# A change to a kernel

A Trainium2 kernel in Tile for eight cores. Each change is traced through the code before it is run; then its result is given, and at the end why.

## The inputs

From the reference program:

~~~python
kernel_name = 'mk_conv_preact_d2_conv_nhwc256_r2_291665'
_drawn_inputs = setup_float32
def setup_float32(seed: int=0):
    np.random.seed(seed)
    _w = jnp.asarray
    def _rec_inputs():
        import jax
        import jax.numpy as jnp
        _gk = jax.random.key(0)
        x = 7.22e-05 + 1 * jax.random.normal(jax.random.fold_in(_gk, 1), (32, 32, 32, 128), jnp.float32)
        return x
    x = _rec_inputs()
    def _L0_conv_setup():
        import jax, jax.numpy as jnp
        import numpy as np
        B, V, H, CIN, S = (32, 32, 32, 128, 128)
        key = jax.random.key(0)
        k1, k2 = jax.random.split(key)
        x = jax.random.normal(k1, (B, V, H, CIN), dtype=jnp.float32)
        accumulators = jax.random.uniform(k2, (V, H, CIN, S), dtype=jnp.float32, minval=0.1, maxval=1.1)
        return {'x': x, 'accumulators': accumulators}
    _L0_conv_all = _L0_conv_setup()
    _L0_conv_in = {k: v for k, v in _L0_conv_all.items() if k in ('accumulators',)}
    del _L0_conv_all
    def _L1_conv_setup():
        import jax, jax.numpy as jnp
        import numpy as np
        NEG_SLOPE = 0.01
        LN_EPS = 1e-05
        L2_EPS = 1e-12
        key = jax.random.key(0)
        ks = jax.random.split(key, 8)
        B, T, N, C = (16, 32, 32, 128)
        local_feat = jax.random.normal(ks[0], (B, T, N, C), dtype=jnp.float32)
        global_feat = jax.random.normal(ks[1], (B, C), dtype=jnp.float32)
        pos = jax.random.normal(ks[2], (B, T * N, 3), dtype=jnp.float32)
        adj_w = jax.random.normal(ks[3], (C, C), dtype=jnp.float32) * (1.0 / np.sqrt(C))
        affine_w = jax.random.normal(ks[4], (C, C), dtype=jnp.float32) * np.sqrt(2.0 / C)
        affine_b = jnp.zeros((C,), dtype=jnp.float32)
        ln_g = jnp.ones((C,), dtype=jnp.float32)
        ln_b = jnp.zeros((C,), dtype=jnp.float32)
        return {'local_feat': local_feat, 'global_feat': global_feat, 'pos': pos, 'adj_w': adj_w, 'affine_w': affine_w, 'affine_b': affine_b, 'ln_g': ln_g, 'ln_b': ln_b}
    _L1_conv_all = _L1_conv_setup()
    _L1_conv_in = {k: v for k, v in _L1_conv_all.items() if k in ('global_feat', 'pos', 'adj_w', 'affine_w', 'affine_b', 'ln_g', 'ln_b')}
    del _L1_conv_all
    return {'x': x, 'L0_conv_accumulators': _L0_conv_in['accumulators'], 'L1_conv_global_feat': _L1_conv_in['global_feat'], 'L1_conv_pos': _L1_conv_in['pos'], 'L1_conv_adj_w': _L1_conv_in['adj_w'], 'L1_conv_affine_w': _L1_conv_in['affine_w'], 'L1_conv_affine_b': _L1_conv_in['affine_b'], 'L1_conv_ln_g': _L1_conv_in['ln_g'], 'L1_conv_ln_b': _L1_conv_in['ln_b']}
def setup_float32(seed=0):
    import zlib
    import numpy as np
    out = dict(_drawn_inputs(seed))
    spreads = {'L1_conv_affine_b': (0.0, 0.1), 'L1_conv_ln_g': (1.0, 0.2), 'L1_conv_ln_b': (0.0, 0.1)}
    factors = {}
    for name, (base, spread) in spreads.items():
        noise = np.random.default_rng([zlib.crc32(name.encode()), seed]).standard_normal(out[name].shape)
        drawn = base * np.exp(spread * noise) if base else spread * noise
        out[name] = jnp.asarray(drawn.astype(out[name].dtype))
    for name, factor in factors.items():
        out[name] = (out[name] * factor).astype(out[name].dtype)
    return out
def setup_inputs():
    return {k: jnp.asarray(v).astype(jnp.bfloat16) for k, v in setup_float32(0).items()}
~~~

## The kernel

This version passes the check below. Parts that the changes do not touch are left out, as marked.

~~~python
import numpy as np
from concourse import mybir
import concourse.bass as bass
from concourse.libnrt import PhysicalAddress
from concourse.replica_groups import get_dma_mask_from_physical, logical_to_physical_core_id
BF = mybir.dt.bfloat16
F = mybir.dt.float32
ALU = mybir.AluOpType
ACT = mybir.ActivationFunctionType
AX = mybir.AxisListType
ENG = mybir.EngineType
G8 = [list(range(8))]
RB = 14.667662567
CB = 2.0 ** -8
LN2 = 0.6931471805599453
def input_shard_spec():
    a = ("core_a", "core_b", "hbm")
    return {
        "x": (None, a, None, None),
        "L0_conv_accumulators": (a, None, None, None),
    }
def kernel(tc, ins, outs):
# ... lines 23 to 30 left out
    with es:
        const = es.enter_context(tc.sbuf_pool(name="const", bufs=1))
        main = es.enter_context(tc.sbuf_pool(name="main", bufs=1))
        work = es.enter_context(tc.sbuf_pool(name="work", bufs=2))
        gpool = es.enter_context(tc.sbuf_pool(name="gpool", bufs=3))
        epool = es.enter_context(tc.sbuf_pool(name="epool", bufs=4))
        dpool = es.enter_context(tc.tile_pool(name="dpool", bufs=1, space=bass.MemoryType.DRAM))
        xt = main.tile([128, 32, 128], BF, name="xt")
# ... lines 39 to 42 left out
        acc = [main.tile([128, 4, 4, 256], BF, name="acc%d" % i) for i in range(4)]
        W = const.tile([128, 128], BF, name="W")
        Aw = const.tile([128, 128], BF, name="Aw")
        vecs = const.tile([128, 3, 128], BF, name="vecs")
        bcol = const.tile([128, 1], BF, name="bcol")
        nc.sync.dma_start(out=bcol[:], in_=ins["L1_conv_affine_b"][:].rearrange("(d o) -> d o", o=1))
        nc.sync.dma_start(out=W[:], in_=ins["L1_conv_adj_w"][:, :])
        nc.sync.dma_start(out=Aw[:], in_=ins["L1_conv_affine_w"][:, :])
        for i, n in enumerate(("L1_conv_ln_g", "L1_conv_ln_b")):
            nc.sync.dma_start(out=vecs[:, i + 1, :], in_=ins[n][:].partition_broadcast(128))
        def load_acc(i, v):
            return nc.sync.dma_start(out=acc[i][:, v], in_=accv[:, v, 4 * i:4 * i + 4])
        for v in range(4):
            load_acc(0, v)
        def block_ones(t, cols, step_p, step_c, width, val):
            nc.gpsimd.memset(t, val)
            nc.gpsimd.affine_select(out=t, in_=t, compare_op=ALU.is_ge, fill=0.0, base=0,
                                    pattern=[[-step_c, cols]], channel_multiplier=step_p)
            nc.gpsimd.affine_select(out=t, in_=t, compare_op=ALU.is_ge, fill=0.0, base=width - 1,
                                    pattern=[[step_c, cols]], channel_multiplier=-step_p)
        bsel = const.tile([128, 32], BF, name="bsel")
        block_ones(bsel[:], 32, 1, 4, 4, 2.0 ** -12)
        ident = const.tile([128, 128], BF, name="ident")
# ... lines 66 to 68 left out
        bselT = const.tile([32, 128], F, name="bselT")
# ... lines 70 to 74 left out
        cen = const.tile([128, 128], BF, name="cen")
# ... lines 76 to 78 left out
        gavg = const.tile([128, 32, 4], F, name="gavg")
# ... lines 80 to 84 left out
        onesf = const.tile([128, 1], F, name="onesf")
        nc.gpsimd.memset(onesf[:], 1.0)
        ones = const.tile([128, 1], BF, name="ones")
        nc.gpsimd.memset(ones[:], 1.0)
        epsb = const.tile([128, 1], F, name="epsb")
        nc.gpsimd.memset(epsb[:], 1e-5)
        rnb = const.tile([128, 1], F, name="rnb")
        rnbx = const.tile([128, 1], F, name="rnbx")
        nc.gpsimd.memset(rnbx[:], RB)
        sb_ = const.tile([128, 1], F, name="sb_")
        nc.gpsimd.memset(sb_[:], -12 * LN2)
        esel = const.tile([128, 32, 64], BF, name="esel")
        nid = const.tile([128, 32], BF, name="nid")
        nc.gpsimd.tensor_scalar(nid[:], ident[:, 0:32], -1.0, None, op0=ALU.mult)
        nc.gpsimd.tensor_copy(esel[:], nid[:].rearrange("p (h o) -> p h o", o=1).broadcast_to([128, 32, 64]))
        e_t = [main.tile([128, 4, 4, 33], BF, name="e%d" % i) for i in range(3)]
        for t in e_t:
            nc.gpsimd.memset(t[:, :, :, 32:33], 1.0)
        rhs2 = const.tile([128, 256], BF, name="rhs2")
        bcB = const.tile([128, 4, 128], BF, name="bcB")
        hs = [main.tile([128, 8, 128], BF, name="hs%d" % i) for i in range(2)]
        cb = const.tile([128, 1], F, name="cb")
        nc.gpsimd.memset(cb[:], CB)
        zt = const.tile([128, 128], BF, name="zt")
        nc.vector.memset(zt[:], 0.0)
        def warm(pool, n, **kw):
            d = pool.tile([128, 512], F, name="warm", **kw)
            for _ in range(n):
                nc.tensor.matmul(d[:], lhsT=zt[:, 0:128], rhs=zt.rearrange("p (o f) -> p o f", o=1).broadcast_to([128, 4, 128]), start=True, stop=True, skip_group_check=True)
        mxs = [const.tile([128, 128], BF, name="mx%d" % i) for i in range(2)]
        mTs = [const.tile([128, 128], BF, name="mT%d" % i) for i in range(2)]
        for t in mxs:
            nc.gpsimd.memset(t[:], 0.0)
        MR = [slice(0, 8), slice(8, 32)]
        x2 = main.tile([128, 32, 128], BF, name="x2")
        xs = x2
        def xs_scale(ch, a=0, b=8):
            sl = slice(8 * ch + a, 8 * ch + b)
            nc.vector.tensor_tensor(xs[:, sl, :], xt[:, sl, :], ssx[:, 0:1, :].broadcast_to([128, b - a, 128]), op=ALU.mult)
        def xs_shift(ch, a=0, b=8):
            sl = slice(8 * ch + a, 8 * ch + b)
            nc.vector.tensor_tensor(xs[:, sl, :], xs[:, sl, :], ssx[:, 1:2, :].broadcast_to([128, b - a, 128]), op=ALU.add)
        ps0 = ExitStack()
        ps = ps0.enter_context(tc.psum_pool(name="psL0", bufs=2))
        flag = const.tile([1, 1], mybir.dt.int32, name="flag")
        wr = const.tile([128, 1], F, name="wr")
        def bound():
            sb = [const.tile([128, 128], BF, name="wm%d" % i) for i in range(2)]
            prev = W
            for i in range(3):
                wp = ps.tile([128, 128], F, name="wp%d" % i, tag="pt")
                nc.tensor.matmul(wp[:], lhsT=prev[:], rhs=prev[:], start=True, stop=True)
                if i < 2:
                    nc.vector.tensor_scalar(sb[i][:], wp[:], 1e4, -1e4, op0=ALU.min, op1=ALU.max)
                    prev = sb[i]
            ws = const.tile([128, 128], F, name="ws")
            nc.scalar.activation(ws[:], wp[:], ACT.Square, accum_out=wr[:])
        def bound_flag():
            wt = ps.tile([128, 1], F, name="wt", tag="pt")
            nc.tensor.matmul(wt[:], lhsT=onesf[:].broadcast_to([128, 128]), rhs=wr[:], start=True, stop=True)
            nc.vector.tensor_scalar(flag[:], wt[0:1, :], 2.4 ** 16, None, op0=ALU.is_le)
            nc.vector.tensor_scalar(rnb[:], wt[:], 2.4 ** 16, RB + 40.0, op0=ALU.is_le, op1=ALU.mult)
            nc.vector.tensor_scalar(rnb[:], rnb[:], -40.0, None, op0=ALU.add)
        def weights():
            wc = ps.tile([128, 2, 512], F, name="wc", tag="pt")
            nc.tensor.matmul(wc[:, 0, 0:128], lhsT=Aw[:], rhs=cen[:], start=True, stop=True)
            nc.tensor.matmul(wc[:, 1, 0:128], lhsT=bcol[:].broadcast_to([128, 128]), rhs=cen[:], start=True, stop=True)
            nc.scalar.copy(rhs2[:, 0:128], wc[:, 0, 0:128])
            nc.scalar.activation(bcB[:, 0, :], wc[:, 1, 0:128], ACT.Identity, bias=cb[:])
            for i in range(1, 4):
                nc.gpsimd.tensor_copy(bcB[:, i, :], bcB[:, 0, :])
            nc.gpsimd.tensor_copy(rhs2[:, 128:256], W[:])
        with tc.manual_schedule(engines={ENG.PE, ENG.DVE}):
            warm(ps, 6, tag="yp")
            s1 = ps.tile([32, 2, 128], F, name="s1", tag="R")
            s2 = ps.tile([32, 2, 128], F, name="s2", tag="R")
            xm = main.tile([128, 32, 32], BF, name="xm")
# ... lines 162 to 172 left out
            for k in range(2):
                xk = xt[:, 16 * k:16 * k + 16, :].rearrange("p h (g i) -> p (h g) i", i=4)
                xmk = xm1[:, 16 * k:16 * k + 16].rearrange("p h g i -> p (h g) i")
                nc.vector.tensor_tensor(xmk, xk[:, :, 0:2], xk[:, :, 2:4], op=ALU.max)
            st = const.tile([32, 64], F, name="st")
            nc.vector.tensor_reduce(st[:, 0:32], s1[:, 0].rearrange("b (g i) -> b g i", i=4), axis=AX.X, op=ALU.add)
# ... lines 179 to 182 left out
            sg = const.tile([32, 8, 64], F, name="sg")
            with tc.collective(replica_groups=G8, shared_outs=[sg[:]], sems=1) as cc:
                inc = cc.remote_dma_broadcast_einops(sg[:], st[:], remote_sem=cc.sems[0], repeat="R p f -> S p R f")
                cc.wait_inc(cc.sems[0], inc, acquire=[sg[:]])
            def xm_(k):
                xmk = xm1[:, 16 * k:16 * k + 16].rearrange("p h g i -> p (h g) i")
                nc.vector.tensor_tensor(xm[:, 16 * k:16 * k + 16].rearrange("p h g -> p (h g)"), xmk[:, :, 0], xmk[:, :, 1], op=ALU.max)
            mv = const.tile([32, 64], F, name="mv")
            red = nc.vector.tensor_reduce(mv[:], sg.rearrange("b r f -> b f r"), axis=AX.X, op=ALU.add)
            ss = const.tile([32, 64], F, name="ss")
            tmp = const.tile([32, 32], F, name="tmp")
            nc.vector.tensor_tensor(tmp[:], mv[:, 0:32], mv[:, 0:32], op=ALU.mult)
            nc.vector.tensor_tensor(tmp[:], mv[:, 32:64], tmp[:], op=ALU.subtract)
            nc.vector.tensor_scalar(tmp[:], tmp[:], 0.0, 1e-5, op0=ALU.max, op1=ALU.add)
            nc.scalar.activation(tmp[:], tmp[:], ACT.Ln)
            nc.scalar.activation(ss[:, 0:32], tmp[:], ACT.Exp, scale=-0.5)
            xm_(0)
            nc.vector.scalar_tensor_tensor(ss[:, 32:64], mv[:, 0:32], -1.0, ss[:, 0:32], op0=ALU.mult, op1=ALU.mult)
            sse = ps.tile([128, 64], F, name="sse", tag="yp")
            nc.tensor.matmul(sse[:], lhsT=bselT[:], rhs=ss[:], start=True, stop=True)
            xm_(1)
            for k in range(4, 16):
                d = load_acc(k // 4, k % 4)
                tc.add_manual_dep(d.ins, red.ins.name, mybir.DependencyInfo(mybir.DependencyClass.Sync, mybir.DependencyReason.DATA))
            warm(ps, 4, tag="pt")
            ssc = const.tile([128, 2, 32], BF, name="ssc")
            nc.vector.tensor_copy(ssc[:], sse.rearrange("p (t g) -> p t g", t=2))
            ssx = const.tile([128, 2, 128], BF, name="ssx")
            def m_norm(i, eng, t):
                x_ = xm[:, MR[i], :]
                n = MR[i].stop - MR[i].start
                eng.tensor_tensor(x_, x_, ssc[:, t:t + 1, :].broadcast_to([128, n, 32]), op=(ALU.mult, ALU.add)[t])
            def m_max(i):
                nc.vector.tensor_reduce(mxs[i][:, MR[i]], xm[:, MR[i], :], axis=AX.X, op=ALU.max)
                mtp = ps.tile([128, 128], BF, name="mtp%d" % i, tag="R")
                nc.tensor.transpose(mtp[:], mxs[i][:], ident[:])
                return mtp
# ... lines 220 to 230 left out
        Y = main.tile([128, 4, 8, 128], BF, name="Y")
        x1 = [main.tile([128, 8, 128], BF, name="x1_%d" % i) for i in range(4)]
        bst = main.tile([128, 4, 4, 6], F, name="bst")
        def bn(b, ch):
            nc.vector.bn_stats(bst[:, b, ch, :], Y[:, ch].rearrange("p r (b f) -> p r b f", b=4)[:, :, b, :])
        with tc.collective(replica_groups=G8, shared_outs=[Y[:]], sems=4) as cc, ps0:
            def l0_exp(u):
                ch, u2 = divmod(u, 2)
                et = e_t[u % 3]
                yp = ps.tile([128, 2, 2, 128], F, name="yp")
# ... lines 241 to 249 left out
            def l0_out(u):
                ch, u2 = divmod(u, 2)
                et = e_t[u % 3]
                pt = ps.tile([128, 2, 512], F, name="pt")
# ... lines 254 to 262 left out
                R = ps.tile([128, 4, 128], F, name="R")
# ... lines 264 to 267 left out
                L = work.tile([128, 4, 4, 33], F, name="L")
                nc.scalar.activation(L.rearrange("p (q a) v b -> p a q (v b)", a=2), pt[:, :, 0:264].rearrange("p a (q f) -> p a q f", q=2), ACT.Ln)
                T = work.tile([128, 4, 4, 32], F, name="T")
# ... lines 271 to 273 left out
                nc.vector.tensor_tensor(xo, T[:], R.rearrange("p h (b v) -> p h v b", v=4), op=ALU.add)
                if u2 == 1:
                    inc = cc.remote_dma_broadcast_einops(Y[:, ch], x1[ch][:], remote_sem=cc.sems[ch], rearrange="R P S F -> S P R F")
                    incs.append(inc)
            incs = []
            def arrived(ch):
                cc.wait_inc(cc.sems[ch], incs[ch], acquire=[Y[:, ch]])
            with tc.manual_schedule(engines={ENG.PE, ENG.DVE}):
                xs_scale(0, 4, 8)
                xs_shift(0, 4, 8)
                l0_exp(0)
                l0_exp(1)
                warm(ps, 4, tag="pt")
                mtp = m_max(1)
                xs_scale(1)
                nc.vector.tensor_copy(mTs[1][:], mtp[:])
                xs_shift(1)
                xs_scale(2)
                xs_shift(2)
                for u in range(8):
                    if 0 < u < 7:
                        l0_exp(u + 1)
                    l0_out(u)
                    if u == 1:
                        xs_scale(3)
                        xs_shift(3)
                    if u == 0:
                        bound_flag()
                    if u == 3:
                        arrived(0)
                        for b in range(4):
                            bn(b, 0)
                    if u == 4:
                        arrived(1)
                        bn(0, 1)
                        bn(1, 1)
                warm(ps, 15, tag="yp")
                arrived(2)
                bn(0, 2)
                bn(1, 2)
                for b in (2, 3):
                    bn(b, 1)
                bn(2, 2)
                arrived(3)
                bn(0, 3)
        gat = [[(main.tile([128, 8, w], BF, name="gat%d_%d" % (i, c)), c) for c in range(0, 512, w)] for i, w in enumerate([512] * 5 + [256] * 3)]
        gats = [t[:] for l in gat for t, _ in l]
        obs = [main.tile([128, 4, 128], BF, name="ob%d" % i) for i in range(8)]
        gm = const.tile([128, 4, 4], F, name="gm")
        m2 = const.tile([128, 4, 2], F, name="m2")
        bag = const.tile([128, 4, 2], F, name="bag")
        nmr = const.tile([128, 4], F, name="nmr")
        with tc.collective(replica_groups=G8, shared_outs=gats, sems=13) as cc, \
                tc.psum_pool(name="psS", bufs=3, reuse_waits="tile") as psS, \
                tc.psum_pool(name="psU", bufs=2, reuse_waits="tile") as psU, \
                tc.psum_pool(name="psM", bufs=3, reuse_waits="tile") as psM:
            def gn_a(b0, b1):
                n = b1 - b0
                for b in range(b0, b1):
                    nc.vector.bn_aggr(bag[:, b], bst[:, b])
                a = slice(b0, b1)
                if n == 1:
                    nc.vector.scalar_tensor_tensor(bag[:, b0, 1:2], bag[:, b0, 0:1], bag[:, b0, 0:1], bag[:, b0, 1:2], op0=ALU.mult, op1=ALU.add)
                else:
                    nc.vector.tensor_tensor(m2[:, a, 0], bag[:, a, 0], bag[:, a, 0], op=ALU.mult)
                    nc.vector.tensor_tensor(bag[:, a, 1], m2[:, a, 0], bag[:, a, 1], op=ALU.add)
            def gn_b(b0, b1):
                n = b1 - b0
                a = slice(b0, b1)
                gp = psM.tile([128, n, 2], F, name="gp", tag="misc")
                nc.tensor.matmul(gp.rearrange("p b t -> p (b t)"), lhsT=gavg.rearrange("p a b -> p (a b)"),
                                 rhs=bag[:, a, :].rearrange("p b t -> p (b t)"), start=True, stop=True)
                return gp
            def gn_d(b0, b1, gp):
                n = b1 - b0
                a = slice(b0, b1)
                nc.vector.tensor_copy(gm[:, a, 0:2], gp[:])
                if n == 1:
                    nc.vector.scalar_tensor_tensor(gm[:, a, 2], gm[:, a, 0], gm[:, b0, 0:1], gm[:, a, 1], op0=ALU.mult, op1=ALU.subtract)
                else:
                    nc.vector.tensor_tensor(gm[:, a, 2], gm[:, a, 0], gm[:, a, 0], op=ALU.mult)
                    nc.vector.tensor_tensor(gm[:, a, 2], gm[:, a, 2], gm[:, a, 1], op=ALU.subtract)
                nc.vector.tensor_scalar(gm[:, a, 2], gm[:, a, 2], 0.0, -1.0, op0=ALU.min, op1=ALU.mult)
                nc.scalar.activation(gm[:, a, 3], gm[:, a, 2], ACT.Ln, bias=epsb[:])
                nc.scalar.activation(gm[:, a, 3], gm[:, a, 3], ACT.Exp, scale=-0.5)
            def gn_c(b0, b1):
                a = slice(b0, b1)
                nc.vector.scalar_tensor_tensor(nmr[:, a], gm[:, a, 0], -1.0, gm[:, a, 3], op0=ALU.mult, op1=ALU.mult)
            st_ = [dict() for _ in range(4)]
            def pro_g(b):
                g = gpool.tile([128, 4, 8, 32], BF, name="g")
                nc.vector.tensor_scalar(g[:], Y.rearrange("p a r (b f) -> p a r b f", b=4)[:, :, :, b, :],
                                        gm[:, b, 3:4], nmr[:, b:b + 1], op0=ALU.mult, op1=ALU.add)
                gf = g.rearrange("p a r f -> p (a r f)")
                g2 = work.tile([128, 1024], BF, name="g2")
                if b == 0:
                    nc.vector.tensor_tensor(g2[:, 0:640], gf[:, 0:640], gf[:, 0:640], op=ALU.mult)
                    nc.scalar.activation(g2[:, 640:1024], gf[:, 640:1024], ACT.Square)
# ... lines 372 to 374 left out
                q = work.tile([128, 8, 128], BF, name="q")
                qn = work.tile([128, 8, 128], BF, name="qn")
                st_[b].update(gf=gf, g2=g2, q=q, qn=qn, qf=qn.rearrange("d i f -> d (i f)").rearrange("d (ch rv j) -> d j rv ch", ch=4, j=8))
            def pro_x(b):
                xc = main.tile([128, 1024], BF, name="xc%d" % b)
                for ch in range(4):
                    nc.gpsimd.tensor_copy(xc.rearrange("p (r v ch j) -> p ch r v j", ch=4, v=4, j=8)[:, ch],
                                          Y[:, ch].rearrange("p r (b v j) -> p r b v j", b=4, v=4)[:, :, b])
                st_[b].update(xc=xc)
            def pro_nq(b):
                nq = psM.tile([128, 8], F, name="nq", tag="misc")
                g2 = st_[b]["g2"]
                for i in range(8):
                    nc.tensor.matmul(nq[:, i:i + 1], lhsT=g2[:, 128 * i:128 * i + 128], rhs=ones[:], start=True, stop=True, skip_group_check=True)
                st_[b].update(nq=nq)
            def pro_rn(b):
                rn = const.tile([128, 8], F, name="rn%d" % b)
                rnh = const.tile([128, 8], BF, name="rnh") if b == 0 else None
                nc.vector.tensor_scalar(rn[:], st_[b]["nq"][:], 1e-24, None, op0=ALU.max)
                nc.scalar.activation(rn[:], rn[:], ACT.Ln, scale=2.0 ** 40)
                if b == 0:
                    nc.scalar.activation(rnh[:], rn[:], ACT.Exp, scale=-0.5, bias=rnb[:])
                nc.scalar.activation(rn[:], rn[:], ACT.Exp, scale=-0.5, bias=rnb[:])
                st_[b].update(rn=rn, rnh=rnh)
            def pro_n(b):
                pro_nq(b)
                pro_rn(b)
            def pro_rd(b):
                if b >= 2:
                    rnh = const.tile([128, 8], BF, name="rnh%d" % b)
                    rd = dpool.tile([128, 8], BF, name="rd%d" % b)
                    rB = const.tile([128, 128, 8], BF, name="rB%d" % b)
                    nc.vector.tensor_copy(rnh[:], st_[b]["rn"][:])
                    nc.sync.dma_start(out=rd[:], in_=rnh[:])
                    nc.sync.dma_start(out=rB.rearrange("d p i -> d (p i)"), in_=rd[:].rearrange("p i -> (p i)").partition_broadcast(128))
                    st_[b].update(rB=rB)
            def h_mm(b, a, t):
                gf = st_[b]["gf"]
                for k in range(4):
                    i = 4 * a + k
                    nc.tensor.matmul(t[:, k], lhsT=gf[:, 128 * i:128 * i + 128], rhs=rhs2[:, 0:128], start=True, stop=True, skip_group_check=True)
            def h_evac(b, a, t):
                nc.vector.tensor_tensor(hs[b % 2][:, 4 * a:4 * a + 4, 0:128], t, bcB[:], op=ALU.add)
            def pro_h(b, a):
                t = psM.tile([128, 4, 128], F, name="hp", tag="misc")
                h_mm(b, a, t)
                h_evac(b, a, t[:])
            def pro_qm(b, a):
                t = psM.tile([128, 4, 128], F, name="qp", tag="misc")
                gf = st_[b]["gf"]
                for k in range(4):
                    i = 4 * a + k
                    nc.tensor.matmul(t[:, k], lhsT=gf[:, 128 * i:128 * i + 128], rhs=W[:], start=True, stop=True, skip_group_check=True)
                nc.vector.tensor_tensor(st_[b]["q"][:, 4 * a:4 * a + 4, :], t[:],
                                        st_[b]["rn"][:, 4 * a:4 * a + 4].rearrange("p (i o) -> p i o", o=1).broadcast_to([128, 4, 128]), op=ALU.mult)
            def pro_qd(b, a):
                t = psM.tile([128, 4, 128], F, name="qp", tag="misc")
                nc.tensor.matmul(t.rearrange("p k f -> p (k f)"), lhsT=W[:], rhs=st_[b]["gf"][:, 512 * a:512 * a + 512], start=True, stop=True)
                h = slice(4 * a, 4 * a + 4)
                nc.vector.tensor_tensor(st_[b]["qn"][:, h], t[:], st_[b]["rB"].rearrange("d p i -> d i p")[:, h], op=ALU.mult)
            def pro_q(b):
                qT = psM.tile([128, 8, 128], BF, name="qT", tag="misc")
                for i in range(8):
                    nc.tensor.transpose(qT[:, i], st_[b]["q"][:, i], ident[:])
                nc.vector.tensor_copy(st_[b]["qn"][:], qT[:])
            def pro_first():
                b = 0
                s0 = st_[0]
                ht = [psU.tile([128, 4, 128], F, name="ht%d" % a, tag="u") for a in range(2)]
                q0 = [psS.tile([128, 512], F, name="q%d" % a, tag="S") for a in range(2)]
# ... lines 445 to 457 left out
                rB = [psM.tile([128, 4, 128], BF, name="rB%d" % a, tag="misc") for a in range(2)]
                for i in range(8):
                    nc.tensor.transpose(rB[i // 4][:, i % 4], s0["rnh"][:, i:i + 1].broadcast_to([128, 128]), ident[:])
                def q_first(a):
                    h = slice(4 * a, 4 * a + 4)
                    nc.vector.tensor_tensor(s0["qn"][:, h], s0["q"][:, h], rB[a][:], op=ALU.mult)
# ... lines 464 to 469 left out
            def core_s(k):
                un, i = divmod(k, 8)
                b, hf = divmod(un, 2)
                S = psS.tile([128, 512], F, name="S")
                nc.tensor.matmul(S[:], lhsT=st_[b]["gf"][:, 128 * i:128 * i + 128], rhs=st_[b]["qf"][:, 4 * hf:4 * hf + 4], start=True, stop=True)
                E = epool.tile([128, 512], BF, name="E")
                nc.scalar.activation(E[:], S[:], ACT.Exp, scale=st_[b]["rn"][:, i:i + 1])
                Es[k] = E
            def core_av(k):
                un, i = divmod(k, 8)
                if i == 0:
                    us[un] = psU.tile([128, 4, 128], F, name="u")
                u, E = us[un], Es.pop(k)
                for jj in range(4):
                    nc.tensor.matmul(u[:, jj], lhsT=E[:, 128 * jj:128 * jj + 128], rhs=hs[(un // 2) % 2][:, i, :],
                                     start=(i == 0 and jj == 0), stop=(i == 7), skip_group_check=True)
            ts_ = {}
            def post_a(un):
                u = us.pop(un)
                sm = work.tile([128, 2, 4], F, name="sm")
                ust = work.tile([128, 4, 6], F, name="ust")
                uag = work.tile([128, 4, 2], F, name="uag")
# ... lines 492 to 497 left out
                nc.scalar.activation(sm[:, 1], sm[:, 0], ACT.Ln, scale=2.0 ** -24)
                nc.scalar.activation(sm[:, 1], sm[:, 1], ACT.Exp, scale=-0.5, bias=sb_[:])
                ts_[un] = (u, uag, sm)
            def post_t(un):
                u, uag, sm = ts_[un]
                t = work.tile([128, 4, 128], BF, name="t")
                nc.vector.tensor_tensor(sm[:, 0], uag[:, :, 0], sm[:, 1], op=ALU.mult)
                nc.vector.tensor_tensor(t[:], u[:], sm[:, 1].rearrange("p (c o) -> p c o", o=1).broadcast_to([128, 4, 128]), op=ALU.mult)
                nc.gpsimd.tensor_tensor(t[:], t[:], sm[:, 0].rearrange("p (c o) -> p c o", o=1).broadcast_to([128, 4, 128]), op=ALU.subtract)
                ts_[un] = t
            def post_p(un):
                t = ts_[un]
                nc.gpsimd.tensor_tensor(t[:], t[:], vecs[:, 1:2, :].broadcast_to([128, 4, 128]), op=ALU.mult)
                nc.gpsimd.tensor_tensor(t[:], t[:], vecs[:, 2:3, :].broadcast_to([128, 4, 128]), op=ALU.add)
            def post_b(un):
                b, hf = divmod(un, 2)
                t = ts_.pop(un)
                t2 = work.tile([128, 4, 128], BF, name="t2")
                nc.vector.scalar_tensor_tensor(t2[:], t[:], 0.01, t[:], op0=ALU.mult, op1=ALU.max)
                ym = psM.tile([128, 4, 128], BF, name="ym", tag="misc")
                for jj in range(4):
                    nc.tensor.transpose(ym[:, jj], st_[b]["xc"].rearrange("p (t j) -> p j t", j=8)[:, 4 * hf + jj], ident[:])
                nc.vector.tensor_tensor(obs[un][:], t2[:], ym[:], op=ALU.add)
            def send(un, cols=(0, 512), sems=None, groups=((1, 2, 3, 4, 5, 6, 7),), last=False):
                b, hf = divmod(un, 2)
                c0, c1 = cols
                sems = sems or [un]
                obf = obs[un].rearrange("p j c -> p (j c)")[:, c0:c1]
                gt = next(t for t, c in gat[un] if c == c0)
                for arm in tc.SwitchCoreId([ENG.Pool], n=128):
                    r = arm.logical % 8
                    root = arm.logical - r
                    d = logical_to_physical_core_id(root, 0)
                    if r == 0:
                        if un == 0:
                            cc.wait_entry_barrier(synchronizes=gats)
                        for sem, grp in zip(sems, groups):
                            n_inc = sum(bin(get_dma_mask_from_physical(logical_to_physical_core_id(root + k, 0), d)).count("1") for k in grp)
                            cc.wait_inc(cc.sems[sem], n_inc, acquire=[gt[:, grp[0]:grp[-1] + 1]])
                    else:
                        dst = PhysicalAddress.from_phys(d)
                        sem = next(s_ for s_, grp in zip(sems, groups) if r in grp)
                        cc.remote_dma(gt[:, r], obf, remote_sem=cc.sems[sem], pid=dst.pnc, routing_id=dst.rid,
                                      dma_engine_mask=get_dma_mask_from_physical(arm.pa.phys, d), local_sem=cc.sems[11])
                        if last:
                            n_loc = 11 * bin(get_dma_mask_from_physical(arm.pa.phys, d)).count("1")
                            cc.wait_inc(cc.sems[11], n_loc, acquire_for_writing=[t_[:] for t_ in obs], block_collective=True)
                ov = out_d.rearrange("(r b p f) c -> p r b (f c)", r=8, b=4, f=8)[:, :, b, 512 * hf + c0:512 * hf + c1]
                nc.sync.dma_start(out=ov[:, 0], in_=obf, cond=(pid == 0))
                for grp in groups:
                    g0, g1 = grp[0], grp[-1] + 1
                    nc.sync.dma_start(out=ov[:, g0:g1], in_=gt[:, g0:g1], cond=(pid == 0))
            def tail_ym(un):
                b, hf = divmod(un, 2)
                ym = psM.tile([128, 4, 128], BF, name="ym", tag="misc")
                for jj in range(4):
                    nc.tensor.transpose(ym[:, jj], st_[b]["xc"].rearrange("p (t j) -> p j t", j=8)[:, 4 * hf + jj], ident[:])
                yms[un] = ym
            def stats_a(un, mid=None):
                u = us.pop(un)
                sm = work.tile([128, 2, 4], F, name="sm")
                ust = work.tile([128, 4, 6], F, name="ust")
                uag = work.tile([128, 4, 2], F, name="uag")
                t = work.tile([128, 4, 128], BF, name="t")
                for jj in range(4):
                    nc.vector.bn_stats(ust[:, jj], u[:, jj])
                    if jj == 1 and mid:
                        mid()
                ts_[un] = t, sm, u, uag, ust
            def stats_b(un):
                t, sm, u, uag, ust = ts_[un]
                for jj in range(4):
                    nc.vector.bn_aggr(uag[:, jj], ust[:, jj])
                nc.vector.scalar_tensor_tensor(sm[:, 0], uag[:, :, 0], 1e-5 / CB ** 2, uag[:, :, 0], op0=ALU.mult, op1=ALU.mult)
                nc.vector.tensor_tensor(sm[:, 0], uag[:, :, 1], sm[:, 0], op=ALU.add)
                nc.scalar.activation(sm[:, 1], sm[:, 0], ACT.Ln, scale=2.0 ** -24)
                nc.scalar.activation(sm[:, 1], sm[:, 1], ACT.Exp, scale=-0.5, bias=sb_[:])
            def stats(un):
                stats_a(un)
                stats_b(un)
            def centre(un, j0=0, j1=4):
                t, sm, u, uag, ust = ts_[un]
                for jj in range(j0, j1):
                    nc.vector.scalar_tensor_tensor(t[:, jj], u[:, jj], uag[:, jj, 0:1], vecs[:, 1, :], op0=ALU.subtract, op1=ALU.mult)
            def norm(un, j0=0, j1=4):
                t, sm = ts_[un][:2]
                for jj in range(j0, j1):
                    nc.vector.scalar_tensor_tensor(t[:, jj], t[:, jj], sm[:, 1, jj:jj + 1], vecs[:, 2, :], op0=ALU.mult, op1=ALU.add)
            def norm_p(un, j0=0, j1=4):
                t, sm = ts_[un][:2]
                n = j1 - j0
                t = t[:, j0:j1]
                nc.gpsimd.tensor_tensor(t, t, sm[:, 1, j0:j1].rearrange("p (c o) -> p c o", o=1).broadcast_to([128, n, 128]), op=ALU.mult)
                nc.gpsimd.tensor_tensor(t, t, vecs[:, 2:3, :].broadcast_to([128, n, 128]), op=ALU.add)
            def norm_act(un, j0, j1):
                t, sm, u, uag, ust = ts_[un]
                nc.vector.scalar_tensor_tensor(sm[:, 0], uag[:, :, 0], -1.0, sm[:, 1], op0=ALU.mult, op1=ALU.mult)
                for jj in range(j0, j1):
                    nc.scalar.activation(t[:, jj], u[:, jj], ACT.Identity, scale=sm[:, 1, jj:jj + 1], bias=sm[:, 0, jj:jj + 1])
            def affine(un, j0, j1, eng=nc.vector):
                t = ts_[un][0][:, j0:j1]
                for v, op in ((1, ALU.mult), (2, ALU.add)):
                    eng.tensor_tensor(t, t, vecs[:, v:v + 1, :].broadcast_to([128, j1 - j0, 128]), op=op)
            def leak(un, j0=0, j1=4):
                t = ts_[un][0]
                t2 = work.tile([128, 4, 128], BF, name="t2")
                nc.vector.scalar_tensor_tensor(t2[:, j0:j1], t[:, j0:j1], 0.01, t[:, j0:j1], op0=ALU.mult, op1=ALU.max)
                t2s[un, j0] = t2
            def add(un, j0=0, j1=4):
                nc.vector.tensor_tensor(obs[un][:, j0:j1], t2s.pop((un, j0))[:, j0:j1], yms[un][:, j0:j1], op=ALU.add)
            yms, t2s = {}, {}
            FIRST, LAST = (0, 2), (2, 4)
            def finish_half(un, h, sem):
                leak(un, *h)
                add(un, *h)
                send(un, (128 * h[0], 128 * h[1]), sem)
            def turn4():
                stats(4)
                centre(4)
            def turn5():
                stats(5)
                centre(5, *FIRST)
                leak(4)
                add(4)
                send(4)
                norm_p(5, *FIRST)
                centre(5, *LAST)
                norm_p(5, *LAST)
            def turn6():
                stats(6)
                leak(5, *FIRST)
                leak(5, *LAST)
                add(5, *FIRST)
                send(5, (0, 256), [5])
                centre(6, 0, 1)
                add(5, *LAST)
                send(5, (256, 512), [12])
                centre(6, 1, 2)
                norm(6, *FIRST)
                norm_act(6, *LAST)
                affine(6, *LAST, nc.gpsimd)
                leak(6, *FIRST)
            def turn7():
                def mid():
                    add(6, *FIRST)
                    send(6, (0, 256), [6])
                stats_a(7, mid)
                stats_b(7)
                leak(6, *LAST)
                centre(7, 0, 1)
                add(6, *LAST)
                send(6, (256, 512), [10])
                centre(7, 1, 2)
                norm_act(7, *LAST)
                norm(7, *FIRST)
                finish_half(7, FIRST, [7])
                affine(7, *LAST)
                leak(7, *LAST)
                add(7, *LAST)
                send(7, (256, 512), [8, 9], ((1, 2, 3, 4), (5, 6, 7)), last=True)
            inj = []
            def at(k, f, *a):
                inj.append((k, f, a))
            for un in range(4):
                o = 8 * (un + 1)
                at(o, post_a, un)
                at(o + 2.6, post_t, un)
                at(o + 3.8, post_p, un)
                d = (11.6, 12.6, 10.8, 9)[un]
                at(o + d, post_b, un)
                at(o + d + 0.1, send, un)
            at(40, turn4)
            at(42.5, norm_p, 4)
            at(48, turn5)
            at(56, turn6)
            at(64, turn7)
            for un in range(4, 8):
                at((42, 50, 55, 61)[un - 4], tail_ym, un)
            for b, ks, qm in ((1, (None, 2.2, 3, 4, 5, 6, 7.9), pro_qm), (2, (8.7, 13.7, 17, 18, 24, 25.5, None), pro_qd),
                              (3, (22.4, 26.2, 33, 34, 38.2, 39.2, None), pro_qd)):
                for k, f, a in zip(ks, (pro_g, pro_n, pro_h, pro_h, qm, qm, pro_q), ((), (), (0,), (1,), (0,), (1,), ())):
                    if k is not None:
                        at(k, f, b, *a)
            at(16.4, pro_rd, 2)
            at(28.3, pro_rd, 3)
            at(19, pro_x, 2)
            at(30.5, pro_x, 3)
            inj.sort(key=lambda e: e[0])
            with tc.manual_schedule(engines={ENG.PE, ENG.DVE, ENG.Pool, ENG.SP}):
                gn_a(0, 1)
                gp = gn_b(0, 1)
                bn(1, 3)
                gn_d(0, 1, gp)
                warm(psS, 7, tag="S")
                bn(2, 3)
                bn(3, 2)
                gn_c(0, 1)
                pro_g(0)
                gp, evac = pro_first()
                core_s(0)
                gn_d(1, 4, gp)
                evac(0)
                core_s(1)
                evac(1)
                core_s(2)
                gn_c(1, 4)
                pro_g(1)
                pro_x(0)
                pro_x(1)
                for k in range(64):
                    if k + 3 < 64:
                        core_s(k + 3)
                    core_av(k)
                    while inj and inj[0][0] < k + 1:
                        _, f, a = inj.pop(0)
                        f(*a)
                for _, f, a in inj:
                    f(*a)
        safe = nc.values_load(flag[0:1, 0:1], min_val=0, max_val=1, skip_runtime_bounds_check_because="0 or 1 from a compare")
        with tc.If(safe < 1):
# ... lines 718 to 720 left out
            En, ob = (scr[2][:, 1024 * i:1024 * i + 1024] for i in range(2))
            t1, t2 = (scr[2][:, 2048 + 128 * i:2048 + 128 * i + 128] for i in range(2))
            mine = scr[3]
            gs = const.tile([128, 2], F, name="gs")
            rn = const.tile([128, 8], F, name="rnx")
            sm = const.tile([128, 12], F, name="smx")
            hst = hs[0]
            with tc.psum_pool(name="psX", bufs=1) as ps:
                with tc.For_i(0, 4) as bi:
# ... lines 730 to 734 left out
                    pa = ps.tile([128, 512], F, name="pa")
                    for i in range(8):
                        nc.tensor.matmul(pa[:, i:i + 1], lhsT=g2[:, 128 * i:128 * i + 128], rhs=ones[:], start=True, stop=True, skip_group_check=True)
                    nc.vector.tensor_scalar(rn[:], pa[:, 0:8], 1e-24, None, op0=ALU.max)
                    nc.scalar.activation(rn[:], rn[:], ACT.Ln, scale=2.0 ** 40)
                    nc.scalar.activation(rn[:], rn[:], ACT.Exp, scale=-0.5, bias=rnbx[:])
                    pt = ps.tile([128, 8, 128], BF, name="ptx")
# ... lines 742 to 747 left out
                    nc.vector.tensor_copy(nfT, pt.rearrange("p i f -> p (i f)"))
                    nc.vector.tensor_copy(xcp.rearrange("p (j rv ch) -> p ch rv j", j=8, ch=4), yb.rearrange("p (ch rv j) -> p ch rv j", ch=4, j=8))
                    for a in range(2):
                        nc.tensor.matmul(pa[:], lhsT=W[:], rhs=nfT[:, 512 * a:512 * a + 512], start=True, stop=True)
                        nc.vector.tensor_copy(qn.rearrange("p (j rv ch) -> p ch rv j", j=8, ch=4)[:, 2 * a:2 * a + 2],
                                              pa.rearrange("p (ch rv j) -> p ch rv j", ch=2, j=8))
                    for a in range(2):
                        for k in range(4):
                            nc.tensor.matmul(pa[:, 128 * k:128 * k + 128], lhsT=g[:, 512 * a + 128 * k:512 * a + 128 * k + 128], rhs=rhs2[:, 0:128],
                                             start=True, stop=True, skip_group_check=True)
                        nc.vector.tensor_tensor(hst[:, 4 * a:4 * a + 4, 0:128], pa.rearrange("p (k f) -> p k f", k=4), bcB[:], op=ALU.add)
                    S = ps.tile([128, 1024], F, name="Sx")
                    u = ps.tile([128, 128], F, name="ux")
                    xT = ps.tile([128, 128], BF, name="xTx")
                    for j in range(8):
                        for a in range(2):
                            nc.tensor.matmul(S[:, 512 * a:512 * a + 512], lhsT=qn[:, 128 * j:128 * j + 128], rhs=nfT[:, 512 * a:512 * a + 512], start=True, stop=True)
                        nc.vector.tensor_reduce(sm[:, 0:1], S[:], axis=AX.X, op=ALU.max)
                        nc.vector.tensor_scalar(sm[:, 0:1], sm[:, 0:1], -1.0, None, op0=ALU.mult)
                        nc.scalar.activation(En, S[:], ACT.Exp, bias=sm[:, 0:1])
                        for i in range(8):
                            nc.tensor.transpose(pt[:, i], En[:, 128 * i:128 * i + 128], ident[:])
                        nc.vector.tensor_copy(Et, pt.rearrange("p i f -> p (i f)"))
                        for i in range(8):
                            nc.tensor.matmul(u[:], lhsT=Et[:, 128 * i:128 * i + 128], rhs=hst[:, i, :], start=(i == 0), stop=(i == 7))
                        nc.tensor.transpose(xT[:], xcp[:, 128 * j:128 * j + 128], ident[:])
                        nc.vector.bn_stats(sm[:, 2:8], u[:])
                        nc.vector.bn_aggr(sm[:, 8:10], sm[:, 2:8])
                        nc.scalar.activation(sm[:, 1:2], sm[:, 8:9], ACT.Square, scale=1e-5 ** 0.5 / CB)
                        nc.vector.tensor_tensor(sm[:, 1:2], sm[:, 1:2], sm[:, 9:10], op=ALU.add)
                        nc.scalar.activation(sm[:, 1:2], sm[:, 1:2], ACT.Ln, scale=2.0 ** -24)
                        nc.scalar.activation(sm[:, 1:2], sm[:, 1:2], ACT.Exp, scale=-0.5, bias=sb_[:])
                        nc.vector.tensor_scalar(t1, u[:], sm[:, 8:9], sm[:, 1:2], op0=ALU.subtract, op1=ALU.mult)
                        nc.vector.tensor_tensor(t1, t1, vecs[:, 1, :], op=ALU.mult)
                        nc.vector.tensor_tensor(t1, t1, vecs[:, 2, :], op=ALU.add)
                        nc.vector.scalar_tensor_tensor(t2, t1, 0.01, t1, op0=ALU.mult, op1=ALU.max)
                        nc.vector.tensor_tensor(ob[:, 128 * j:128 * j + 128], t2, xT[:], op=ALU.add)
                    nc.vector.tensor_copy(mine[:, bass.ds(bi * 1024, 1024)], ob)
            with tc.collective(replica_groups=G8, shared_outs=gats, sems=1, stream="exact") as cc:
                for arm in tc.SwitchCoreId([ENG.Pool], n=128):
                    r = arm.logical % 8
                    root = arm.logical - r
                    d = logical_to_physical_core_id(root, 0)
                    if r == 0:
                        cc.wait_entry_barrier(synchronizes=gats)
                        n_inc = 11 * sum(bin(get_dma_mask_from_physical(logical_to_physical_core_id(root + k, 0), d)).count("1") for k in range(1, 8))
                        cc.wait_inc(cc.sems[0], n_inc, acquire=gats)
                    else:
                        dst = PhysicalAddress.from_phys(d)
                        for un in range(8):
                            for gt, c in gat[un]:
                                w = gt.shape[2]
                                cc.remote_dma(gt[:, r], mine[:, 512 * un + c:512 * un + c + w], remote_sem=cc.sems[0], pid=dst.pnc, routing_id=dst.rid,
                                              dma_engine_mask=get_dma_mask_from_physical(arm.pa.phys, d))
                for un in range(8):
                    b, hf = divmod(un, 2)
                    ov = out_d.rearrange("(r b p f) c -> p r b (f c)", r=8, b=4, f=8)[:, :, b, 512 * hf:512 * hf + 512]
                    nc.sync.dma_start(out=ov[:, 0], in_=mine[:, 512 * un:512 * un + 512], cond=(pid == 0))
                    for gt, c in gat[un]:
                        nc.sync.dma_start(out=ov[:, 1:8, c:c + gt.shape[2]], in_=gt[:, 1:8], cond=(pid == 0))
~~~

## The check

Each version is built for the chip and then run in the instruction-level simulator with its race detector on. The run must end, and the outputs must be finite and agree with the reference within bounds. A version can fail by a data race, a semaphore race, a deadlock, NaN or inf, wrong values, a read of memory that it has not written, or a refusal by the build. The simulator fills memory that was never written with NaN and refuses most reads of bytes that still belong to an earlier tile. Tile gives a tile its slot at its first write; tiles of one tag take their slots in the order in which the code first writes them, while other ready work may be reordered; a deadlock over slots is found when the kernel is built.

## Change 1, to the kernel above

~~~diff
--- before.py
+++ after.py
@@ -316,14 +316,14 @@
                 bn(2, 2)
                 arrived(3)
                 bn(0, 3)
-        gat = [[(main.tile([128, 8, w], BF, name="gat%d_%d" % (i, c)), c) for c in range(0, 512, w)] for i, w in enumerate([512] * 5 + [256] * 3)]
+        gat = [[(main.tile([128, 8, w], BF, name="gat%d_%d" % (i, c)), c) for c in range(0, 512, w)] for i, w in enumerate([512] * 4 + [256] * 4)]
         gats = [t[:] for l in gat for t, _ in l]
         obs = [main.tile([128, 4, 128], BF, name="ob%d" % i) for i in range(8)]
         gm = const.tile([128, 4, 4], F, name="gm")
         m2 = const.tile([128, 4, 2], F, name="m2")
         bag = const.tile([128, 4, 2], F, name="bag")
         nmr = const.tile([128, 4], F, name="nmr")
-        with tc.collective(replica_groups=G8, shared_outs=gats, sems=13) as cc, \
+        with tc.collective(replica_groups=G8, shared_outs=gats, sems=14) as cc, \
                 tc.psum_pool(name="psS", bufs=3, reuse_waits="tile") as psS, \
                 tc.psum_pool(name="psU", bufs=2, reuse_waits="tile") as psU, \
                 tc.psum_pool(name="psM", bufs=3, reuse_waits="tile") as psM:
@@ -540,7 +540,7 @@
                         cc.remote_dma(gt[:, r], obf, remote_sem=cc.sems[sem], pid=dst.pnc, routing_id=dst.rid,
                                       dma_engine_mask=get_dma_mask_from_physical(arm.pa.phys, d), local_sem=cc.sems[11])
                         if last:
-                            n_loc = 11 * bin(get_dma_mask_from_physical(arm.pa.phys, d)).count("1")
+                            n_loc = 12 * bin(get_dma_mask_from_physical(arm.pa.phys, d)).count("1")
                             cc.wait_inc(cc.sems[11], n_loc, acquire_for_writing=[t_[:] for t_ in obs], block_collective=True)
                 ov = out_d.rearrange("(r b p f) c -> p r b (f c)", r=8, b=4, f=8)[:, :, b, 512 * hf + c0:512 * hf + c1]
                 nc.sync.dma_start(out=ov[:, 0], in_=obf, cond=(pid == 0))
@@ -616,26 +616,29 @@
                 centre(4)
             def turn5():
                 stats(5)
+                finish_half(4, FIRST, [4])
                 centre(5, *FIRST)
-                leak(4)
-                add(4)
-                send(4)
+                finish_half(4, LAST, [13])
                 norm_p(5, *FIRST)
                 centre(5, *LAST)
                 norm_p(5, *LAST)
+            def leak_p(un, j0, j1):
+                t = ts_[un][0]
+                t2 = work.tile([128, 4, 128], BF, name="t2")
+                nc.gpsimd.scalar_tensor_tensor(t2[:, j0:j1], t[:, j0:j1], 0.01, t[:, j0:j1], op0=ALU.mult, op1=ALU.max)
+                t2s[un, j0] = t2
             def turn6():
                 stats(6)
                 leak(5, *FIRST)
-                leak(5, *LAST)
+                centre(6, 0, 1)
                 add(5, *FIRST)
                 send(5, (0, 256), [5])
-                centre(6, 0, 1)
-                add(5, *LAST)
-                send(5, (256, 512), [12])
                 centre(6, 1, 2)
+                finish_half(5, LAST, [12])
+                norm_act(6, *LAST)
                 norm(6, *FIRST)
-                norm_act(6, *LAST)
                 affine(6, *LAST, nc.gpsimd)
+                leak_p(6, *LAST)
                 leak(6, *FIRST)
             def turn7():
                 def mid():
@@ -643,13 +646,11 @@
                     send(6, (0, 256), [6])
                 stats_a(7, mid)
                 stats_b(7)
-                leak(6, *LAST)
-                centre(7, 0, 1)
+                centre(7, *FIRST)
+                norm_act(7, *LAST)
+                norm(7, *FIRST)
                 add(6, *LAST)
                 send(6, (256, 512), [10])
-                centre(7, 1, 2)
-                norm_act(7, *LAST)
-                norm(7, *FIRST)
                 finish_half(7, FIRST, [7])
                 affine(7, *LAST)
                 leak(7, *LAST)
@@ -667,7 +668,8 @@
                 at(o + d, post_b, un)
                 at(o + d + 0.1, send, un)
             at(40, turn4)
-            at(42.5, norm_p, 4)
+            at(42.5, norm_p, 4, *FIRST)
+            at(42.6, norm_p, 4, *LAST)
             at(48, turn5)
             at(56, turn6)
             at(64, turn7)
@@ -790,7 +792,7 @@
                     d = logical_to_physical_core_id(root, 0)
                     if r == 0:
                         cc.wait_entry_barrier(synchronizes=gats)
-                        n_inc = 11 * sum(bin(get_dma_mask_from_physical(logical_to_physical_core_id(root + k, 0), d)).count("1") for k in range(1, 8))
+                        n_inc = 12 * sum(bin(get_dma_mask_from_physical(logical_to_physical_core_id(root + k, 0), d)).count("1") for k in range(1, 8))
                         cc.wait_inc(cc.sems[0], n_inc, acquire=gats)
                     else:
                         dst = PhysicalAddress.from_phys(d)
~~~

### Trace

1. Hunks in order.
 - `gat` widths: entry 4 goes from one 512-column tile to two of 256; pool `main`, names `gat4_0` and `gat4_256`.
 - `sems=13` becomes `sems=14`: index 13 comes into existence.
 - `n_loc` factor 11 becomes 12, on `cc.sems[11]`.
 - `turn5`: unit 4 goes out in two halves on sems 4 and 13, interleaved with `centre(5, *FIRST)`.
 - New `leak_p`: a Pool `scalar_tensor_tensor` from `t` into a `t2` tile of `work`.
 - `turn6`: `centre(6, 0, 1)` moves up, the second half of 5 goes out through `finish_half`, `norm_act` comes before `norm`, and `leak_p(6, *LAST)` is added.
 - `turn7`: `leak(6, *LAST)` is removed, both centres of 7 come first, and `add(6, *LAST)` follows `norm`.
 - Schedule: `norm_p(4)` splits into 42.5 and 42.6.
 - Exact path: `n_inc` factor 11 becomes 12.

2. Gather tiles. `[512] * 4 + [256] * 4` gives gat[0..3] one tile each and gat[4..7] two each, 4 + 8 = 12 tiles. Bytes per partition for unit 4: 8·512·2 = 8192 before, 2·(8·256·2) = 8192 after, so SBUF use is unchanged. `send(4, (0, 256), ..)` finds c == 0 and `send(4, (256, 512), ..)` finds c == 256; `next(...)` does not run out. Does any call still send unit 4 whole, putting 512 columns into a 256-wide tile? The removed `send(4)` was the only one; the `at(o + d + 0.1, send, un)` loop runs for un 0..3, whose tiles stay at 512. Shapes: `obf` is [128, 256], `gt[:, r]` is [128, 256], and `ov[:, 1:8]` has 256 inner columns.

3. Semaphore indices. Units 0..3 use 0..3; unit 4 uses 4 and 13; unit 5 uses 5 and 12; unit 6 uses 6 and 10; unit 7 uses 7, then 8 and 9; 11 is local. That is 14 distinct indices, 0..13, and `sems=14` covers them. Sem 13 has one `wait_inc` on the root and one DMA from each of cores 1..7, so no two sends meet one wait.

4. Local count. `local_sem=cc.sems[11]` is raised by every non-root send. For a given r, the last send has two groups but issues one DMA, through `next(s_ ...)`. Sends: 4 for units 0..3, then 2 each for 4, 5, 6, 7, which makes 12. The constant 12 matches; the old 4 + 1 + 6 = 11 matches the old constant. Could the wait be met early by other increments? It asks for the total of all twelve, and only these raise it.

5. Exact path. The sender loops `for gt, c in gat[un]`, 12 DMAs per core; `n_inc = 12 * ...` agrees. `mine[:, 512 * un + c:512 * un + c + w]` for un = 4 gives 2048:2304 and 2304:2560, contiguous. The definition of `scr` is left out, but no printed use of it changes.

6. `turn5`. `finish_half(4, FIRST, [4])` does `leak(4, 0, 2)`, `add(4, 0, 2)` and `send(4, (0, 256), [4])`. The `t2s` key is (4, 0), popped by the same `j0`; the LAST half uses (4, 2). `yms[4]` comes from `tail_ym` at 42, before 48. Who writes `t` for unit 4? `centre(4)` at 40 writes all four columns, then `norm_p(4, *FIRST)` at 42.5 and `norm_p(4, *LAST)` at 42.6 write 0:2 and 2:4 on Pool. Both keys are below 48. Does `add(4, *LAST)` overwrite bytes that the first DMA is reading? It writes `obs[4][:, 2:4]`, columns 256..511; the first send reads 0..255. The ranges are disjoint.

7. `t` slots, two buffers. t(4) is first written at 40; t(2) was last read in `post_b(2)` at 24 + 10.8 = 34.8. t(5) at 48 takes the slot of t(3), last read in `post_b(3)` at 41. t(6) is first written by `centre(6, 0, 1)`, now earlier in `turn6`; it needs t(4), whose last reader is `leak(4, *LAST)` in `turn5`. t(7) needs t(5), last read by `leak(5, *LAST)` inside `finish_half(5, LAST, [12])`, ahead of `centre(7, *FIRST)` on DVE. No DVE instruction waits on a later one here.

8. `t2` slots, two buffers, call them A and B. `leak(5, *FIRST)` takes A, released by `add(5, *FIRST)`. `leak(5, *LAST)` takes B, released by the `add` in the same `finish_half`. `leak_p(6, *LAST)` takes A and `leak(6, *FIRST)` takes B. In `turn7`, `mid` runs `add(6, *FIRST)` and frees B; `add(6, *LAST)` frees A; only then does `finish_half(7, FIRST, [7])` need a slot. Unit 7 LAST gets the other. At most two are live. Had `add(6, *LAST)` stayed behind `finish_half(7, ..)`, a third would have been wanted; the printed order avoids that.

9. Can Pool and DVE wait on each other? Pool order in `turn6`: send 5 FIRST, send 5 LAST, `affine(6)`, `leak_p(6)`. `affine` needs `norm_act` on ACT, which needs the DVE write of `sm[:, 0]`, earlier in program order than anything on DVE that needs Pool. DVE first needs `leak_p` at `add(6, *LAST)` in `turn7`. In between, Pool has only send 6 FIRST, whose source is `add(6, *FIRST)` in `mid`, ahead of that point. On the root, Pool also waits for data from the other cores; after its entry wait in send 0, no printed line in this stage makes cores 1..7 wait on later root Pool work, so these waits end.

10. PSUM. u(6) is first written at `core_av(48)` and needs u(4), last read by `centre(4)` at 40. u(7) at 56 needs u(5), last read by `centre(5, *LAST)` in `turn5`, which the hunk leaves in place. `norm_act(7, *LAST)` reads the u(7) bank on ACT after DVE's centres. The Trainium skill says two engines on one bank × quadrant collide, reads included. Here ACT waits for `sm[:, 0]`, written on DVE after both centres, and Tile serializes same-bank pairs of two engines. No later DVE instruction reads u(7). For unit 6 the same line closes it. `ym` tiles: at 61 only yms(6) and yms(7) are live in three buffers, since yms(5) is finished in `turn6`.

11. Values. In `norm_act`, `sm[:, 0]` is overwritten after the Ln that read it; `norm` reads only `sm[:, 1]`, so swapping `norm_act` and `norm` changes nothing. `norm(6, *FIRST)` touches `t[:, 0:2]` and `norm_act` touches 2:4. `leak_p` repeats the leak formula, max(0.01·t, t), after `affine` on the same engine and columns; each Q7 core reads partitions it wrote itself. `t2s[un, j0]` has key (6, 2), popped by `add(6, *LAST)`.

12. Is the `leak_p` operand set legal? All operands are bf16 in SBUF with matching [128, 2, 128] shapes, starting at partition 0, so the skill's ban on GpSimd touching PSUM is not met. Is the opcode itself offered on Pool? Printed Pool calls are `memset`, `affine_select`, `tensor_scalar`, `tensor_copy` and `tensor_tensor`; `scalar_tensor_tensor` appears only on DVE. The Trainium skill does not say that Pool lacks it. This stays a residual risk rather than a finding.

13. Weighing. Counts (12, 12, 14), slots, banks and orders all close. The riskiest new access is `nc.gpsimd.scalar_tensor_tensor(t2[:, j0:j1], ...)`: its slot is freed by `add(5, *FIRST)` and its reader `add(6, *LAST)` comes before the next `t2` tile. If anything fails, a build refusal of that instruction on Pool would come first. The forecast is a pass.

Verdict before the run: it passes the check (chance of passing: 66 in 100).

### Result

The version was refused by the build.

~~~text
ValueError: I-2926: Engine Pool is invalid for TensorScalarPtr instruction. Must be DVE. A scalar_tensor_tensor runs only on the Vector engine (DVE), and the compiler refuses the program. Use nc.vector.scalar_tensor_tensor
~~~

## Trying a fix

The message refuses a `TensorScalarPtr` instruction on engine Pool and says that a `scalar_tensor_tensor` runs only on DVE. Change 1 adds the only such call on Pool, `nc.gpsimd.scalar_tensor_tensor(t2[:, j0:j1], ...)` in `leak_p`, called once from `turn6` for unit 6, columns 2:4. Every other printed `scalar_tensor_tensor` is on `nc.vector`. Step 12 asked whether Pool offers the opcode and left it as a risk. The repair has to supply max(0.01·t, t) in `t2` by instructions that Pool takes. Moving the call to `nc.vector` would also build, but would drop the change's aim of doing this leak on Pool. A `tensor_scalar` by 0.01 into `t2`, followed by a `tensor_tensor` max of `t2` and `t`, keeps engine, tile and order.

~~~diff
--- before.py
+++ after.py
@@ -626,5 +626,6 @@
                 t = ts_[un][0]
                 t2 = work.tile([128, 4, 128], BF, name="t2")
-                nc.gpsimd.scalar_tensor_tensor(t2[:, j0:j1], t[:, j0:j1], 0.01, t[:, j0:j1], op0=ALU.mult, op1=ALU.max)
+                nc.gpsimd.tensor_scalar(t2[:, j0:j1], t[:, j0:j1], 0.01, None, op0=ALU.mult)
+                nc.gpsimd.tensor_tensor(t2[:, j0:j1], t2[:, j0:j1], t[:, j0:j1], op=ALU.max)
                 t2s[un, j0] = t2
             def turn6():
~~~

Both call forms already appear on Pool, `tensor_scalar` for `nid` and `tensor_tensor` in `norm_p`; only `ALU.max` is new there. The product is rounded to bf16 before the max instead of after it, which leaves the value unchanged. No tile or count is added, and each core rereads only its own partitions. The slots of `t2`, the 12 local sends and the 14 semaphores close in the recount. The remaining risk is a refusal of max on Pool or a fault hidden by the refusal. Chance of passing: 83 in 100.

The patched version was refused by the build.

~~~text
AssertionError: tensor_tensor on nc.gpsimd: max with in0 dt.bfloat16, in1 dt.bfloat16 and out dt.bfloat16 has no Pool-engine datapath: with a floating-point out the Pool engine runs only pow, or add, subtract and mult on floating-point inputs (neuron-cc: NCC_IBIR766 "the Pool engine only supports pow/add/subtract/mult for float TensorTensor", or NCC_IXCG966 / NCC_IXCG083 when in0 is a 32- or 64-bit integer); use nc.vector.tensor_tensor
~~~

### A second try, on top of the first

The first cause held and its refusal of `scalar_tensor_tensor` is gone, but the patch fell short: its own second line is now refused. The message says that with a floating-point output a Pool `tensor_tensor` runs only pow, or add, subtract and mult on floating-point inputs. `t2` and `t` are bf16 and the op is `ALU.max`. The other printed Pool `tensor_tensor` calls, in `post_t`, `post_p`, `norm_p` and `affine`, use mult, add or subtract. The repair can take this `tensor_tensor` max from an engine that has it. Moving that line to `nc.vector` leaves the product on Pool, the part of the leak that Pool can do, and keeps the place of `leak_p` in `turn6`. Pow-based forms of the max would alter the arithmetic for no need.

~~~diff
--- before.py
+++ after.py
@@ -627,5 +627,5 @@
                 t2 = work.tile([128, 4, 128], BF, name="t2")
                 nc.gpsimd.tensor_scalar(t2[:, j0:j1], t[:, j0:j1], 0.01, None, op0=ALU.mult)
-                nc.gpsimd.tensor_tensor(t2[:, j0:j1], t2[:, j0:j1], t[:, j0:j1], op=ALU.max)
+                nc.vector.tensor_tensor(t2[:, j0:j1], t2[:, j0:j1], t[:, j0:j1], op=ALU.max)
                 t2s[un, j0] = t2
             def turn6():
~~~

A bf16 max by `tensor_tensor` on DVE already builds for `xmk`. DVE now waits inside `turn6` for the Pool product, which waits for `affine` and, through it, `norm_act`; all precede the max in code order and need nothing from later DVE work, so no cycle arises. Tile orders the two engines. The `t2` slot is still taken by the Pool write and freed by `add(6, *LAST)`. A fault elsewhere that both refusals hid remains the main risk. Chance of passing: 88 in 100.

The patched version passed the check.

The run confirms the split: Pool multiplies, DVE takes the maximum. It was not run on a chip. The patch cures the fault, but it gives up part of the change: DVE still handles these columns and waits for Pool inside `turn6`, so `leak(6, *FIRST)`, which does not read what Pool wrote, comes behind that wait. The max could have stood later, before `add(6, *LAST)`. The forecast's "A bf16 max by `tensor_tensor` on DVE already builds for `xmk`" guesses at left-out lines, where `xm1` gets its dtype. No other printed call needs mending.

## Why change 1 failed

The deciding rule comes from the build's message: a `scalar_tensor_tensor` belongs to the Vector engine alone. Shapes, dtype and memory play no part in it. Before the change the leak of unit 6, columns 2:4, was `leak(6, *LAST)` on `nc.vector`, which kept these lines legal.

The first try met a second rule, on its own new line: for a floating-point result, Pool's `tensor_tensor` covers add, subtract, mult and pow, not max. The kernel without the tries had no such line, so this fault was not one that the first had hidden.

On a chip. The build refuses this version, so no program exists and nothing reaches a chip.

The trace in hindsight. Step 12 went wrong. It reached the right line and asked the right question, whether the opcode is offered on Pool, then set the answer aside as "a residual risk rather than a finding". It had positive evidence for the operands only and none for the opcode. Step 13 did name a build refusal of that instruction as the first thing to fail, yet forecast a pass. It also says wrongly that `add(6, *LAST)` comes before the next `t2` tile: `leak(6, *FIRST)` takes one directly after `leak_p`. That does no harm, since `work` has two buffers and only those two are live.

The printed code leaned the other way: the `scalar_tensor_tensor` calls that pass are on `nc.vector`, while Pool work is written as separate `tensor_tensor` calls, as in `post_p` and `norm_p`, even where a scale and a shift follow each other. That is a hint, not proof. The same listing could have warned the first try, since the Pool `tensor_tensor` calls use mult, add or subtract and the max calls are on DVE.

Step 8 ends on a false aside. The version before already had `add(6, *LAST)` ahead of `finish_half(7, FIRST, [7])`, so it could not have "stayed behind". Nor would a third `t2` have been live, since `mid` has by then released the one for `(6, 0)`.

Step 9 has two false statements. The DVE write of `sm[:, 0]` in `norm_act(6, *LAST)` is not earlier than everything on DVE that needs Pool: `leak(5, *FIRST)` and the leak in `finish_half(5, LAST, [12])` come before it and read what `norm_p(5)` wrote on Pool. That does no harm, because `norm_p(5)` stands ahead of `affine` and `leak_p` in Pool order. Step 9 also has Pool on the root waiting for data. A plain `cc.wait_inc` itself holds no engine; the root's later reads and writes of its `acquire=` buffers wait. The conclusion there, no cycle between Pool and DVE, is unharmed. It also holds for the patched version, where DVE first needs `leak_p` earlier, at the max inside `turn6`. The counts recheck: 12 tiles, 12 sends, 14 semaphores.

To carry over. When a change moves an operation to another engine, check that the engine accepts that opcode with that ALU operation and dtype, not only its operands. Look for a passing call of the same form on that engine; without one, count the opcode as unproven.
